# A change to a kernel

A Trainium2 kernel in raw Bass. Each change is traced through the code before it is run; then its result is given, and at the end why.

## The inputs

The reference program's inputs, by name, type and shape:

~~~text
x: float32 [6250, 128]
src: int32 [200000]
dst: int32 [200000]
edge_attr_128: float32 [200000, 128]
L0_gnn_W: float32 [128, 128]
L0_gnn_att_src: float32 [4, 32]
L0_gnn_att_dst: float32 [4, 32]
L0_gnn_bias: float32 [128]
L1_gnn_We: float32 [128, 128]
L1_gnn_be: float32 [128]
L1_gnn_W1: float32 [256, 128]
L1_gnn_b1: float32 [128]
L1_gnn_W2: float32 [128, 128]
L1_gnn_b2: float32 [128]
~~~

## The kernel

This version passes the check below. Parts that the changes do not touch are left out, as marked.

~~~python
import concourse.bass as bass
from concourse import mybir
from contextlib import ExitStack
FP32 = mybir.dt.float32
INT32 = mybir.dt.int32
ALU = mybir.AluOpType
ACT = mybir.ActivationFunctionType
N = 6250
E = 200000
C = 128
H = 4
F = C // H
SLOPE = 0.2
EPS = 1e-5
NP = 125
NT = N // NP
SPLIT = 112
J = 16
GE = 128 * J
NG = -(-E // GE)
LAST = E - GE
DUP = (NG * GE - E) // J
assert DUP * J == NG * GE - E and NG % 2 == 0 and NP * NT == N
WIN = 128
NPAD = N + 150
BIG = 1e30
FAR = 1e6
NX = 48
assert NX >= N // WIN and NX % 2 == 0
DUMMY = N
TAB = C + H + 1
TW = TAB + H
ST = TAB + C
def gnn_kernel(nc, x, src, dst, attr, W, att_src, att_dst, bias0, We, be, W1, b1, W2, b2, out):
    ctx = ExitStack()
    with ctx:
        def sb(name, shape, dt=FP32):
            return ctx.enter_context(nc.sbuf_tensor(name, shape, dt))
        def sem(name):
            return ctx.enter_context(nc.semaphore(name))
        def dram(name, shape):
            return nc.dram_tensor(name, shape, FP32, kind="Internal").ap()
        table0 = dram("table0", [N, TAB])
        table1 = dram("table1", [N, C])
        dlogit = dram("dlogit", [NPAD, H])
        peak = dram("peak", [NPAD, H])
        sums0 = dram("sums0", [NPAD, ST])
        sums1 = dram("sums1", [NPAD, C])
        xs = sb("xs", [128, NT, C])
        tab = sb("tab", [128, NT, TW])
        big = sb("big", [128, NT * ST])
        V = [big[:, b * J * TAB:(b + 1) * J * TAB].rearrange("p (j c) -> p j c", c=TAB) for b in range(2)]
        o = 2 * J * TAB
        AT = [big[:, o + b * J * C:o + (b + 1) * J * C].rearrange("p (j c) -> p j c", c=C) for b in range(2)]
        o += 2 * J * C
        SEL = [big[:, o + b * J * WIN:o + (b + 1) * J * WIN].rearrange("p (j w) -> p j w", w=WIN)
               for b in range(2)]
        assert o + 2 * J * WIN <= NT * ST
        allsum = big[:, :].rearrange("p (t c) -> p t c", c=ST)
        zin = big[:, 0:NT * C].rearrange("p (t c) -> p t c", c=C)
        selT = sb("selT", [128, J * 128])
        dsti = sb("dsti", [128, NG, J], INT32)
        dd = sb("dd", [128, NG, J])
        drel = sb("drel", [128, NG, J])
# ... lines 65 to 71 left out
        idx = [sb(f"idx{b}", [128, J], INT32) for b in range(2)]
        iotaf = sb("iotaf", [128, 128])
        ident = sb("ident", [128, 128])
# ... lines 75 to 104 left out
        pre1 = sb("pre1", [128, H, J])
        pre2 = sb("pre2", [128, H, J])
        thru4 = [sb(f"thru4{b}", [128, H]) for b in range(2)]
        thruT = sb("thruT", [H, 128])
        tails = sb("tails", [H, 129])
        peaks = sb("peaks", [128, J, H + 1])
        pen = sb("pen", [128, 1])
        newold = [sb(f"newold{b}", [128, 2, H]) for b in range(2)]
        node = [sb(f"node{b}", [128, 3 * H]) for b in range(2)]
        fold = [sb(f"fold{b}", [128, H]) for b in range(2)]
        lin = sb("lin", [128, J, H])
        lre = sb("lre", [128, J, H])
        state = sb("state", [128, ST])
        nu = sb("nu", [128, 2 * H])
        fd = sb("fd", [128, H])
        def bank(name):
            return ctx.enter_context(nc.psum_tensor(name, [128, 512], FP32))
        pv = [bank(f"pv{b}") for b in range(2)]
        pa = [bank(f"pa{b}") for b in range(2)]
        pt = [bank(f"pt{b}") for b in range(2)]
        pc = bank("pc")
        pm = bank("pm")
        iotap = pc[:, 0:128]
        tailT = pm[0:H, 0:128]
        thruP = pm[0:H, 128:256]
        cback = pm[:, 256:256 + H]
        mg = pm[:, 264:264 + H + 1]
        lk = pm[:, 272:272 + 2 * H * J].rearrange("p (j c) -> p j c", c=2 * H)
        wps = pm[:, 400:400 + H * J].rearrange("p (j c) -> p j c", c=H)
        S = {}
        def s(name):
            if name not in S:
                S[name] = sem(name)
            return S[name]
        names = """x_in idx_dst consts_in ones_done ident_done iota_p
# ... lines 140 to 144 left out
            mnew_b nu_b node_b fd_b fold_b sttr stcp look lin_b lre_b zs_b zm_b w_b wp_b vw_b am_b vm_b
            ms_b mt_b mu_b merged
            sum_in den_r o_n o_b o_r x1_done ln2 y_ready tab1_done tab1_out zpad
            thru_c thru4_b chain beb_done i20 i21 g20 g21 sel2 vm2 z_load z_add z_store g2_started
            z_in zc_r zc_t zc_u zc_m zc_o out_w b2add""".split()
        for n_ in names:
            s(n_)
        block = ctx.enter_context(nc.Block())
        def nodes(ap, width_from, width_to):
            return ap[0:N, width_from:width_to].rearrange("(p t) c -> p t c", t=NT)
        def after(eng, sm, n, lag=0):
            if isinstance(n, int) and n - lag < 0:
                return
            eng.wait_ge(sm, n + (1 - lag))
        def after_dma(eng, sm, count):
            if isinstance(count, int) and count <= 0:
                return
            eng.wait_ge(sm, count * 16)
        def pairs(eng, body, first, count, peel_last=False):
            lo = first
            if first == 0:
                for b in range(2):
                    body(b, b, 0)
                lo = 1
            hi = first + count - (1 if peel_last else 0)
            with eng.Fori(lo, hi) as it:
                for b in range(2):
                    body(it * 2 + b, b, it)
            if peel_last:
                for b in range(2):
                    body(2 * hi + b, b, hi)
        @block.sync
        def _(sp):
# ... lines 178 to 201 left out
            sp.wait_ge(s("pad_z"), 1)
            pads = NPAD - N
            zero = init[:, H:H + 1]
            for ap, wd in ((dlogit, H), (peak, H), (sums0, ST), (sums1, C)):
                rows = ap[N:NPAD, :].rearrange("(p q) c -> p (q c)", p=75)
                n_el = pads // 75 * wd
                done = 0
                while done < n_el:
                    k = min(n_el - done, ST - C - H)
                    sp.dma_start(rows[:, done:done + k], init[0:75, H:H + k]).then_inc(s("pad_out"), 16)
                    done += k
            sp.wait_ge(s("tab_done"), 1)
            for lo, hi in ((0, SPLIT), (SPLIT, NP)):
                for ap, to, frm, wd in ((table0, 0, 0, TAB), (dlogit, 0, TAB, H), (peak, 0, C, H),
                                        (sums0, 0, 0, C)):
                    sp.dma_start(nodes(ap, to, to + wd)[lo:hi], tab[lo:hi, :, frm:frm + wd])\
                        .then_inc(s("tab_out"), 16)
                sp.dma_start(nodes(sums0, C, ST)[lo:hi],
                             init[lo:hi, :].rearrange("p (a c) -> p a c", a=1).to_broadcast([hi - lo, NT, ST - C]))\
                    .then_inc(s("tab_out"), 16)
            def load_edges(n, b, it, start):
                after_dma(sp, s(f"gat{b}"), it * J)
                sp.dma_start(idx[b][:, :], src[bass.DynSlice(start, GE)].rearrange("(p j) -> p j", j=J))\
                    .then_inc(s(f"idx{b}"), 16)
                after(sp, s("am_b"), n, 2)
                sp.dma_start(AT[b], attr[bass.DynSlice(start, GE), :].rearrange("(p j) c -> p j c", j=J))\
                    .then_inc(s(f"attr{b}"), 16)
            def load_peak(n, b, base):
                after_dma(sp, s("m_store"), n)
                sp.dma_start(newold[b][:, 1, :], peak[bass.DynSlice(base, WIN), :]).then_inc(s("st_load"), 16)
                sp.dma_start(node[b][:, 0:H], dlogit[bass.DynSlice(base, WIN), :]).then_inc(s("st_load"), 16)
            def store_peak(n, b, base):
                after(sp, s("mnew_b"), n)
                sp.dma_start(peak[bass.DynSlice(base, WIN), :], newold[b][:, 0, :]).then_inc(s("m_store"), 16)
            def update_sums(n, base):
                after_dma(sp, s("s_store"), n)
                sp.dma_start(state[:, :], sums0[bass.DynSlice(base, WIN), :]).then_inc(s("s_load"), 16)
                after(sp, s("merged"), n)
                sp.dma_start(sums0[bass.DynSlice(base, WIN), :], state[:, :]).then_inc(s("s_store"), 16)
            sp.wait_ge(s("base_i"), 1)
            sp.wait_ge(s("pad_out"), 16 * PADS)
            sp.wait_ge(s("tab_out"), 16 * 10)
            def base_of(g):
                return sp.value_load(basei[0:1, bass.DynSlice(g, 1)], min_val=0, max_val=N)
            def item(n, b, it):
                if isinstance(n, int) and n < 2:
                    load_edges(n, b, it, n * GE)
                base = base_of(n)
                load_peak(n, b, base)
                if not (isinstance(n, int) and n == 0):
                    update_sums(n - 1, base_of(n - 1))
                store_peak(n, b, base)
                if isinstance(n, int) and n + 2 >= NG - 1:
                    if n + 2 == NG - 1:
                        load_edges(n + 2, b, it + 1, LAST)
                elif isinstance(n, int) and n + 2 >= NG:
                    pass
                else:
                    load_edges(n + 2, b, it + 1, (n + 2) * GE)
# ... lines 261 to 276 left out
            def load_idx(n, b, it, start):
                after_dma(sp, s(f"g2{b}"), it * J)
                sp.dma_start(idx[b][:, :], src[bass.DynSlice(start, GE)].rearrange("(p j) -> p j", j=J))\
                    .then_inc(s(f"i2{b}"), 16)
            def update_z(n, base):
                after_dma(sp, s("z_store"), n)
                sp.dma_start(state[:, 0:C], sums1[bass.DynSlice(base, WIN), :]).then_inc(s("z_load"), 16)
                after(sp, s("z_add"), n)
                sp.dma_start(sums1[bass.DynSlice(base, WIN), :], state[:, 0:C]).then_inc(s("z_store"), 16)
# ... lines 286 to 288 left out
            def item2(n, b, it):
                if isinstance(n, int) and n + 2 >= NG - 1:
                    if n + 2 == NG - 1:
                        load_idx(n + 2, b, it + 1, LAST)
                elif not (isinstance(n, int) and n + 2 >= NG):
                    load_idx(n + 2, b, it + 1, (n + 2) * GE)
                update_z(n, base_of(n))
# ... lines 296 to 311 left out
        def _(pool):
# ... lines 313 to 321 left out
            for tl, _, _, _ in tiles:
                pool.memset(tl[:, :], 0.0).then_inc(s("pool_c"), 1)
            pool.memset(edgefix[:, :], 0.0).then_inc(s("pool_c"), 1)
            pool.memset(epsc[:, :], EPS).then_inc(s("pool_c"), 1)
            pool.memset(tails[:, :], -BIG).then_inc(s("pool_c"), 1)
            pool.wait_ge(s("pool_c"), 12)
            for tl, base, cm, pat in tiles:
                pool.affine_select(out=tl[:, :], in_=tl[:, :], compare_op=ALU.not_equal, fill=1.0,
                                   base=base, pattern=pat, channel_multiplier=cm).then_inc(s("pool_c"), 1)
            for c, base in ((0, 0), (1, -127)):
                pool.affine_select(out=edgefix[:, c:c + 1], in_=edgefix[:, c:c + 1], compare_op=ALU.not_equal,
                                   fill=-1.0, base=base, pattern=[[0, 1]], channel_multiplier=1)\
                    .then_inc(s("pool_c"), 1)
            def gather(b, it, rows, table, gat, ix, started):
                pool.wait_ge(s(f"{ix}{b}"), it * 16 + 16)
                pool.sem_inc(s(started), 1)
                for j in range(J):
                    pool.indirect_dma_start(
                        out=V[b][:, j, 0:rows], out_offset=None, in_=table,
                        in_offset=bass.IndirectOffsetOnAxis(ap=idx[b][:, j:j + 1], axis=0))\
                        .then_inc(s(f"{gat}{b}"), 16)
            pool.wait_ge(s("tab_out"), 16 * 10)
            def item(n, b, it):
                after(pool, s("vm_b"), n, 2)
                gather(b, it, TAB, table0, "gat", "idx", "g_started")
            pairs(pool, item, 0, NG // 2)
            pool.wait_ge(s("tab1_out"), 16 * 4)
            def item2(n, b, it):
                after(pool, s("vm2"), n, 2)
                gather(b, it, C, table1, "g2", "i2", "g2_started")
            pairs(pool, item2, 0, NG // 2)
        @block.scalar
        def _(act):
            def a(out_, in_, func, name, **kw):
                return nc.scalar.activation(out_, in_, func, **kw).then_inc(s(name), 1)
            act.wait_ge(s("pad_z"), 1)
            a(iotap, iotaf[:, :], ACT.Copy, "iota_p")
            act.wait_ge(s("w_t"), 2)
            a(wT[:, :], pt[0][:, 0:128], ACT.Copy, "w_tc")
            a(weT[:, :], pt[0][:, 128:256], ACT.Copy, "w_tc")
            act.wait_ge(s("w_aux"), 3)
            a(wcat[:, C:TW], pt[1][:, 0:2 * H + 1], ACT.Copy, "w_auxc")
            a(wew[:, :], pt[1][:, 128:256], ACT.Copy, "w_auxc")
            a(bew[:, :], pt[1][:, 256:384], ACT.Copy, "w_auxc")
            def standard_deviation(k):
                act.wait_ge(s("ln_a"), k)
                a(lnw[0:NP, 1, :], lnw[0:NP, 0, :], ACT.Sqrt, "ln_sq", bias=epsc[0:NP, 0:1])
            def normalised(t, b, k, lag_name):
                a(hb[b][0:NP, 0, :], xs[0:NP, bass.DynSlice(t, 1), :].rearrange("p a c -> p (a c)"),
                  ACT.Relu, "h_ready", scale=rstd[0:NP, bass.DynSlice(t, 1)],
                  bias=nmr[0:NP, bass.DynSlice(t, 1)])
            standard_deviation(1)
            act.wait_ge(s("ln_b"), 1)
            def node0(t, b, it):
                after(act, s("h_tr"), t, 2)
                normalised(t, b, 0, None)
            pairs(act, node0, 0, NT // 2)
            def item(n, b, it):
                n4 = n * 4
                after(act, s("thruT_b"), n)
                if not (isinstance(n, int) and n == 0):
                    act.wait_ge(s("tails_b"), n)
                a(thruT[:, :], thruP, ACT.Copy, "thru_c")
                after(act, s("look"), n, 1)
                for r in range(4):
                    act.wait_ge(s("sttr"), n4 + (r + 1))
                    a(selT[:, r * 512:(r + 1) * 512], pt[r % 2][:, :], ACT.Copy, "stcp")
                after(act, s("fd_b"), n)
                a(fold[b][:, :], fd[:, :], ACT.Exp, "fold_b")
                after(act, s("zm_b"), n)
                a(V[b][:, :, C:C + H], lre[:, :, :], ACT.Exp, "w_b")
                a(wps, lre[:, :, :], ACT.Exp, "wp_b")
            pairs(act, item, 0, NG // 2)
            standard_deviation(2)
            act.wait_ge(s("ln_b"), 2)
            def node1(t, b, it):
                n = t + NT
                act.wait_ge(s("h_tr"), n - 1)
                normalised(t, b, 1, None)
                a(hb[b][0:NP, 1, :], allsum[0:NP, bass.DynSlice(t, 1), TAB:ST].rearrange("p a c -> p (a c)"),
                  ACT.Copy, "y_ready")
            pairs(act, node1, 0, NT // 2)
            act.wait_ge(s("z_in"), 32)
            def node2(t, b, it):
                after(act, s("zc_t"), t, 2)
                a(hb[b][0:NP, 0, :], zin[0:NP, bass.DynSlice(t, 1), :].rearrange("p a c -> p (a c)"),
                  ACT.Copy, "zc_r")
                after(act, s("zc_t"), t)
                a(hT[b][:, 0, 0:NP], pt[b][:, 0:NP], ACT.Relu, "zc_u", bias=b1s[:, 0:1])
            pairs(act, node2, 0, NT // 2)
        @block.tensor
        def _(pe):
# ... lines 414 to 432 left out
            nc.tensor.matmul(pa[0][:, 256 + NG - 1:256 + NG], pick[2][:, :], dd[:, NG - 1, 0:1],
                             start=True, stop=True).then_inc(s("shifted"), 1)
            nc.tensor.matmul(pa[0][:, 384:384 + NG], pick[1][:, :], dd[:, :, J - 1], start=True, stop=True)\
                .then_inc(s("shifted"), 1)
            pe.wait_ge(s("w_auxc"), 3)
            def node0(t, b, it):
                after(pe, s("h_ready"), t)
                after(pe, s("h_trc"), t, 2)
                nc.tensor.transpose(pt[b][:, 0:NP], hb[b][0:NP, 0, :], ident[0:NP, 0:NP]).then_inc(s("h_tr"), 1)
                after(pe, s("h_trc"), t)
                after(pe, s("h_ev"), t, 2)
                nc.tensor.matmul(pv[b][0:NP, 0:TW], hT[b][:, 0, 0:NP], wcat[:, :], start=True, stop=True)\
                    .then_inc(s("h_mm"), 1)
            pairs(pe, node0, 0, NT // 2)
            def item(n, b, it):
                n4 = n * 4
                after(pe, s("thru4_b"), n)
                nc.tensor.transpose(thruP, thru4[b][:, :], ident[:, :]).then_inc(s("thruT_b"), 1)
                after(pe, s("sel_b"), n)
                for r in range(4):
                    if not (isinstance(n, int) and n4 + r - 1 <= 0):
                        pe.wait_ge(s("stcp"), n4 + (r - 1))
                    for q in range(4):
                        ins = nc.tensor.transpose(pt[r % 2][:, q * 128:(q + 1) * 128],
                                                  SEL[b][:, 4 * r + q, :], ident[:, :])
                    ins.then_inc(s("sttr"), 1)
                pe.wait_ge(s(f"attr{b}"), it * 16 + 16)
                after(pe, s("merged"), n, 2)
                for j in range(J):
                    ins = nc.tensor.matmul(pa[b][:, 0:C], SEL[b][:, j, :], AT[b][:, j, :],
                                           start=(j == 0), stop=(j == J - 1))
                ins.then_inc(s("am_b"), 1)
                after(pe, s("pre1_b"), n)
                nc.tensor.transpose(tailT, pre1[:, :, J - 1], ident[:, :]).then_inc(s("tailT_b"), 1)
                after(pe, s("tails_b"), n)
                nc.tensor.matmul(cback, tails[:, 0:128], ident[0:H, 0:H], start=True, stop=True).then_inc(s("cback_b"), 1)
                after(pe, s("pkl_b"), n)
                after(pe, s("pk_b"), n)
                for j in range(J):
                    ins = nc.tensor.matmul(mg, SEL[b][:, j, :], peaks[:, j, :],
                                           start=(j == 0), stop=(j == J - 1))
                ins.then_inc(s("mg_b"), 1)
                after(pe, s("node_b"), n)
                pe.wait_ge(s("stcp"), n4 + 4)
                for j in range(J):
                    ins = nc.tensor.matmul(lk[:, j, :], selT[:, j * 128:(j + 1) * 128], node[b][:, 0:2 * H],
                                           start=True, stop=True)
                ins.then_inc(s("look"), 1)
                after(pe, s("vw_b"), n)
                after(pe, s("w_b"), n)
                for j in range(J):
                    ins = nc.tensor.matmul(pv[b][:, 0:TAB], SEL[b][:, j, :], V[b][:, j, :],
                                           start=(j == 0), stop=(j == J - 1))
                ins.then_inc(s("vm_b"), 1)
            pairs(pe, item, 0, NG // 2)
            def node1(t, b, it):
                after(pe, s("y_ready"), t)
                n = t + NT
                pe.wait_ge(s("h_ready"), n + 1)
                pe.wait_ge(s("h_trc"), n - 1)
                nc.tensor.transpose(pt[b][:, 0:NP], hb[b][0:NP, 0, :], ident[0:NP, 0:NP])
                nc.tensor.transpose(pt[b][:, 128:128 + NP], hb[b][0:NP, 1, :], ident[0:NP, 0:NP])\
                    .then_inc(s("h_tr"), 1)
                pe.wait_ge(s("h_trc"), n + 1)
                pe.wait_ge(s("h_ev"), n - 1)
                nc.tensor.matmul(pv[b][0:NP, 0:C], hT[b][:, 0, 0:NP], w1a[:, :], start=True, stop=False)
                nc.tensor.matmul(pv[b][0:NP, 0:C], hT[b][:, 1, 0:NP], wew[:, :], start=False, stop=True)\
                    .then_inc(s("h_mm"), 1)
            pairs(pe, node1, 0, NT // 2)
            def item2(n, b, it):
                after(pe, s("sel2"), n)
                pe.wait_ge(s(f"g2{b}"), it * 16 * J + 16 * J)
                after(pe, s("z_add"), n, 2)
                for j in range(J):
                    ins = nc.tensor.matmul(pv[b][:, 0:C], SEL[b][:, j, :], V[b][:, j, 0:C],
                                           start=(j == 0), stop=(j == J - 1))
                ins.then_inc(s("vm2"), 1)
# ... lines 510 to 520 left out
        def _(dve):
            v = nc.vector
            count = [0]
            def link(ins):
                count[0] += 1
                ins.then_inc(s("chain"), 1)
                dve.wait_ge(s("chain"), count[0])
            def row(t3, t, lo, hi):
                return t3[0:NP, bass.DynSlice(t, 1), lo:hi].rearrange("p a c -> p (a c)")
# ... lines 530 to 551 left out
            v.tensor_copy(beb[:, :], bes[:, 0:1].to_broadcast([128, 128])).then_inc(s("beb_done"), 1)
# ... lines 553 to 576 left out
            for m in (cont[:, :, :], cin[:, :], thru[:, :]):
                v.tensor_scalar(m, m, -BIG, None, ALU.mult).then_inc(s("masks"), 1)
            v.tensor_tensor(drel[:, :, :], dd[:, :, :], firsts[:, :].rearrange("p (g a) -> p g a", a=1)
                            .to_broadcast([128, NG, J]), ALU.subtract).then_inc(s("masks"), 1)
            dve.wait_ge(s("masks"), 12)
            def node0(t, b, it):
                after(dve, s("h_tr"), t)
                after(dve, s("h_mm"), t, 2)
                v.tensor_copy(hT[b][:, 0, 0:NP], pt[b][:, 0:NP]).then_inc(s("h_trc"), 1)
                after(dve, s("h_mm"), t)
                v.tensor_copy(row(tab, t, 0, TW), pv[b][0:NP, 0:TW]).then_inc(s("h_ev"), 1)
            pairs(dve, node0, 0, NT // 2)
            dve.wait_ge(s("h_ev"), NT)
            v.memset(tab[0:NP, :, TAB - 1:TAB], 1.0).then_inc(s("tab_done"), 1)
            dve.wait_ge(s("iota_p"), 1)
            def select(n, b, name):
                v.tensor_tensor(SEL[b], iotap.rearrange("p (a w) -> p a w", a=1).to_broadcast([128, J, WIN]),
                                drel[:, bass.DynSlice(n, 1), :].rearrange("p a (j c) -> p (a j) c", c=1)
                                .to_broadcast([128, J, WIN]), ALU.is_equal).then_inc(s(name), 1)
            def merge(n, b):
                dve.wait_ge(s("s_load"), n * 16 + 16)
                after(dve, s("fold_b"), n)
                st4 = state[:, 0:C].rearrange("p (h f) -> p h f", f=F)
                v.tensor_tensor(st4, st4, fold[b][:, :].rearrange("p (h a) -> p h a", a=1)
                                .to_broadcast([128, H, F]), ALU.mult).then_inc(s("ms_b"), 1)
                v.tensor_tensor(state[:, C:C + H], state[:, C:C + H], fold[b][:, :], ALU.mult)\
                    .then_inc(s("mt_b"), 1)
                after(dve, s("am_b"), n)
                v.tensor_tensor(state[:, TAB:ST], state[:, TAB:ST], pa[b][:, 0:C], ALU.add)\
                    .then_inc(s("mu_b"), 1)
                after(dve, s("vm_b"), n)
                after(dve, s("ms_b"), n)
                after(dve, s("mt_b"), n)
                after(dve, s("mu_b"), n)
                v.tensor_tensor(state[:, 0:TAB], state[:, 0:TAB], pv[b][:, 0:TAB], ALU.add)\
                    .then_inc(s("merged"), 1)
            def item(n, b, it):
                after(dve, s("vm_b"), n, 2)
                select(n, b, "sel_b")
                after(dve, s("thruT_b"), n, 1)
                v.tensor_copy(thru4[b][:, :], thru[:, bass.DynSlice(n, 1)].to_broadcast([128, H]))\
                    .then_inc(s("thru4_b"), 1)
                v.tensor_copy(cont4[:, :, :], cont[:, bass.DynSlice(n, 1), :].to_broadcast([128, H, J]))\
                    .then_inc(s("cont_b"), 1)
                if not (isinstance(n, int) and n == 0):
                    merge(n - 1, 1 - b)
                dve.wait_ge(s(f"gat{b}"), it * 16 * J + 16 * J)
                v.tensor_copy(logit[:, :, :], V[b][:, :, C:C + H].rearrange("p j h -> p h j"))\
                    .then_inc(s("log_b"), 1)
# ... lines 626 to 628 left out
                v.tensor_tensor_scan(pre1[:, :, :].rearrange(flat), cont4[:, :, :].rearrange(flat),
                                     logit[:, :, :].rearrange(flat), -BIG, ALU.add, ALU.max)\
                    .then_inc(s("pre1_b"), 1)
                after(dve, s("thru_c"), n)
                after(dve, s("tailT_b"), n)
                v.tensor_tensor_scan(tails[:, 1:129], thruT[:, :], tailT, -BIG, ALU.add, ALU.max)\
                    .then_inc(s("tails_b"), 1)
                after(dve, s("cback_b"), n)
                v.scalar_tensor_tensor(out=logit[:, :, 0], in0=cback, scalar=cin[:, bass.DynSlice(n, 1)],
                                       in1=logit[:, :, 0], op0=ALU.add, op1=ALU.max).then_inc(s("carry_b"), 1)
                after(dve, s("carry_b"), n)
                v.tensor_tensor_scan(pre2[:, :, :].rearrange(flat), cont4[:, :, :].rearrange(flat),
                                     logit[:, :, :].rearrange(flat), -BIG, ALU.add, ALU.max)\
                    .then_inc(s("pre2_b"), 1)
                last = isl[:, bass.DynSlice(n, 1), :].rearrange("p a (j c) -> p (a j) c", c=1)
                v.tensor_copy(peaks[:, :, H:H + 1], last).then_inc(s("pkl_b"), 1)
                after(dve, s("pre2_b"), n)
                v.tensor_tensor(peaks[:, :, 0:H], pre2[:, :, :].rearrange("p h j -> p j h"),
                                last.to_broadcast([128, J, H]), ALU.mult).then_inc(s("pk_b"), 1)
                after(dve, s("mg_b"), n)
                v.tensor_scalar(pen[:, :], mg[:, H:H + 1], -1.0, BIG, ALU.add, ALU.mult).then_inc(s("pen_b"), 1)
                dve.wait_ge(s("st_load"), n * 32 + 32)
                after(dve, s("pen_b"), n)
                v.scalar_tensor_tensor(out=newold[b][:, 0, :], in0=mg[:, 0:H], scalar=pen[:, 0:1],
                                       in1=newold[b][:, 1, :], op0=ALU.add, op1=ALU.max)\
                    .then_inc(s("mnew_b"), 1)
                after(dve, s("mnew_b"), n)
                v.tensor_tensor(nu[:, :].rearrange("p (a h) -> p a h", h=H), newold[b][:, :, :],
                                node[b][:, 0:H].rearrange("p (a h) -> p a h", a=1).to_broadcast([128, 2, H]),
                                ALU.add).then_inc(s("nu_b"), 1)
                after(dve, s("nu_b"), n)
                v.scalar_tensor_tensor(out=node[b][:, H:3 * H], in0=nu[:, :], scalar=SLOPE, in1=nu[:, :],
                                       op0=ALU.mult, op1=ALU.max).then_inc(s("node_b"), 1)
                after(dve, s("node_b"), n)
                v.tensor_tensor(fd[:, :], node[b][:, 2 * H:3 * H], node[b][:, H:2 * H], ALU.subtract)\
                    .then_inc(s("fd_b"), 1)
                after(dve, s("look"), n)
                v.tensor_tensor(lin[:, :, :], V[b][:, :, C:C + H], lk[:, :, 0:H], ALU.add).then_inc(s("lin_b"), 1)
                after(dve, s("lin_b"), n)
                v.scalar_tensor_tensor(out=lre[:, :, :], in0=lin[:, :, :], scalar=SLOPE, in1=lin[:, :, :],
                                       op0=ALU.mult, op1=ALU.max).then_inc(s("lre_b"), 1)
                after(dve, s("lre_b"), n)
                v.tensor_tensor(lin[:, :, :], lre[:, :, :], lk[:, :, H:2 * H], ALU.subtract)\
                    .then_inc(s("zs_b"), 1)
                after(dve, s("zs_b"), n)
                v.tensor_scalar(lre[:, :, :], lin[:, :, :], 0.0, None, ALU.min).then_inc(s("zm_b"), 1)
                after(dve, s("wp_b"), n)
                v4 = V[b][:, :, 0:C].rearrange("p j (h f) -> p j h f", f=F)
                v.tensor_tensor(v4, v4, wps.rearrange("p j (h a) -> p j h a", a=1)
                                .to_broadcast([128, J, H, F]), ALU.mult).then_inc(s("vw_b"), 1)
            pairs(dve, item, 0, NG // 2)
            merge(NG - 1, 1)
            dve.wait_ge(s("sum_in"), 32)
# ... lines 682 to 692 left out
            def node1(t, b, it):
                n = t + NT
                dve.wait_ge(s("h_tr"), n + 1)
                dve.wait_ge(s("h_mm"), n - 1)
                v.tensor_copy(hT[b][:, :, 0:NP], pt[b][:, 0:256].rearrange("p (a c) -> p a c", a=2)[:, :, 0:NP])\
                    .then_inc(s("h_trc"), 1)
                dve.wait_ge(s("h_mm"), n + 1)
                v.scalar_tensor_tensor(out=row(tab, t, 0, C), in0=bew[0:NP, :],
                                       scalar=row(allsum, t, TAB - 1, TAB), in1=pv[b][0:NP, 0:C],
                                       op0=ALU.mult, op1=ALU.add).then_inc(s("h_ev"), 1)
# ... lines 703 to 707 left out
            def item2(n, b, it):
                after(dve, s("vm2"), n, 2)
                select(n, b, "sel2")
                dve.wait_ge(s("z_load"), n * 16 + 16)
                after(dve, s("vm2"), n)
                v.tensor_tensor(state[:, 0:C], state[:, 0:C], pv[b][:, 0:C], ALU.add).then_inc(s("z_add"), 1)
            pairs(dve, item2, 0, NG // 2)
            dve.wait_ge(s("b2add"), 1)
            def node2(t, b, it):
                after(dve, s("zc_m"), t)
                v.tensor_tensor(row(tab, t, 0, C), pv[b][0:NP, 0:C], row(xs, t, 0, C), ALU.add)\
                    .then_inc(s("zc_o"), 1)
            pairs(dve, node2, 0, NT // 2)
CONSTS = 1 + 2 * H + 4 + 2 + 2
PADS = 0
for _wd in (H, H, ST, C):
    PADS += -(-((NPAD - N) // 75 * _wd) // (ST - C - H))
_INS = ['x', 'src', 'dst', 'edge_attr_128', 'L0_gnn_W', 'L0_gnn_att_src', 'L0_gnn_att_dst', 'L0_gnn_bias',
        'L1_gnn_We', 'L1_gnn_be', 'L1_gnn_W1', 'L1_gnn_b1', 'L1_gnn_W2', 'L1_gnn_b2']
def kernel(**inputs):
# ... lines 728 to 733 left out
    for name in _INS:
        a = _np.ascontiguousarray(inputs[name])
        arrays[f"in_{name}_dram"] = a
        args.append(nc.dram_tensor(f"in_{name}_dram", a.shape, _mybir.dt.from_np(a.dtype), kind="ExternalInput").ap())
    args.append(nc.dram_tensor("out_0_dram", (N, C), _mybir.dt.float32, kind="ExternalOutput").ap())
# ... lines 739 to 742 left out
~~~

## The check

Each version is built for the chip and then run in the instruction-level simulator with its race detector on. The run must end, and the outputs must be finite and agree with the reference within bounds. A version can fail by a data race, a semaphore race, a deadlock, NaN or inf, wrong values, a read of memory that it has not written, or a refusal by the build. The simulator fills memory that was never written with NaN and refuses most reads of bytes that still belong to an earlier tile.

## Change 1, to the kernel above

~~~diff
--- before.py
+++ after.py
@@ -3,8 +3,10 @@
 from contextlib import ExitStack
 FP32 = mybir.dt.float32
 INT32 = mybir.dt.int32
+BF16 = mybir.dt.bfloat16
 ALU = mybir.AluOpType
 ACT = mybir.ActivationFunctionType
+AX = mybir.AxisListType
 N = 6250
 E = 200000
 C = 128
@@ -30,6 +32,9 @@
 DUMMY = N
 TAB = C + H + 1
 TW = TAB + H
+NK = 3
+DL = H + NK * H // 2
+QUART = J // 4
 ST = TAB + C
 def gnn_kernel(nc, x, src, dst, attr, W, att_src, att_dst, bias0, We, be, W1, b1, W2, b2, out):
     ctx = ExitStack()
@@ -42,7 +47,7 @@
             return nc.dram_tensor(name, shape, FP32, kind="Internal").ap()
         table0 = dram("table0", [N, TAB])
         table1 = dram("table1", [N, C])
-        dlogit = dram("dlogit", [NPAD, H])
+        dlogit = dram("dlogit", [NPAD, DL])
         peak = dram("peak", [NPAD, H])
         sums0 = dram("sums0", [NPAD, ST])
         sums1 = dram("sums1", [NPAD, C])
@@ -58,7 +63,11 @@
         assert o + 2 * J * WIN <= NT * ST
         allsum = big[:, :].rearrange("p (t c) -> p t c", c=ST)
         zin = big[:, 0:NT * C].rearrange("p (t c) -> p t c", c=C)
-        selT = sb("selT", [128, J * 128])
+        selH = sb("selH", [128, J, WIN], BF16)
+        selT = sb("selT", [128, J * 128], BF16)
+        identH = sb("identH", [128, 128], BF16)
+        dlog = sb("dlog", [128, NT, DL])
+        dres = sb("dres", [128, NT, H])
         dsti = sb("dsti", [128, NG, J], INT32)
         dd = sb("dd", [128, NG, J])
         drel = sb("drel", [128, NG, J])
@@ -107,10 +116,17 @@
         thru4 = [sb(f"thru4{b}", [128, H]) for b in range(2)]
         thruT = sb("thruT", [H, 128])
         tails = sb("tails", [H, 129])
-        peaks = sb("peaks", [128, J, H + 1])
+        pkf = sb("pkf", [128, J, H])
+        pkr = sb("pkr", [128, J, H])
+        peaks = sb("peaks", [128, J, NK * H + 1], BF16)
+        mgs = sb("mgs", [128, H])
+        shr = sb("shr", [128, H])
+        lks = sb("lks", [128, J, 2 * H])
         pen = sb("pen", [128, 1])
         newold = [sb(f"newold{b}", [128, 2, H]) for b in range(2)]
-        node = [sb(f"node{b}", [128, 3 * H]) for b in range(2)]
+        node = [sb(f"node{b}", [128, DL + NK * H // 2 + 2 * H]) for b in range(2)]
+        SH = DL + NK * H // 2
+        parts = [node[b][:, H:SH].bitcast(BF16) for b in range(2)]
         fold = [sb(f"fold{b}", [128, H]) for b in range(2)]
         lin = sb("lin", [128, J, H])
         lre = sb("lre", [128, J, H])
@@ -128,8 +144,9 @@
         tailT = pm[0:H, 0:128]
         thruP = pm[0:H, 128:256]
         cback = pm[:, 256:256 + H]
-        mg = pm[:, 264:264 + H + 1]
-        lk = pm[:, 272:272 + 2 * H * J].rearrange("p (j c) -> p j c", c=2 * H)
+        mg = pm[:, 264:264 + NK * H + 1]
+        lk = pc[:, 128:128 + 2 * NK * H * J].rearrange("p (j c) -> p j c", c=2 * NK * H)
+        ptH = [pt[b][:, :].bitcast(BF16) for b in range(2)]
         wps = pm[:, 400:400 + H * J].rearrange("p (j c) -> p j c", c=H)
         S = {}
         def s(name):
@@ -145,7 +162,7 @@
             mnew_b nu_b node_b fd_b fold_b sttr stcp look lin_b lre_b zs_b zm_b w_b wp_b vw_b am_b vm_b
             ms_b mt_b mu_b merged
             sum_in den_r o_n o_b o_r x1_done ln2 y_ready tab1_done tab1_out zpad
-            thru_c thru4_b chain beb_done i20 i21 g20 g21 sel2 vm2 z_load z_add z_store g2_started
+            thru_c selh_b pkf_b pr_b pk1_b pk2_b mgs_b sh0_b sr_b sh1_b sh2_b lks_b dl thru4_b chain beb_done i20 i21 g20 g21 sel2 vm2 z_load z_add z_store g2_started
             z_in zc_r zc_t zc_u zc_m zc_o out_w b2add""".split()
         for n_ in names:
             s(n_)
@@ -202,7 +219,7 @@
             sp.wait_ge(s("pad_z"), 1)
             pads = NPAD - N
             zero = init[:, H:H + 1]
-            for ap, wd in ((dlogit, H), (peak, H), (sums0, ST), (sums1, C)):
+            for ap, wd in ((dlogit, DL), (peak, H), (sums0, ST), (sums1, C)):
                 rows = ap[N:NPAD, :].rearrange("(p q) c -> p (q c)", p=75)
                 n_el = pads // 75 * wd
                 done = 0
@@ -212,8 +229,8 @@
                     done += k
             sp.wait_ge(s("tab_done"), 1)
             for lo, hi in ((0, SPLIT), (SPLIT, NP)):
-                for ap, to, frm, wd in ((table0, 0, 0, TAB), (dlogit, 0, TAB, H), (peak, 0, C, H),
-                                        (sums0, 0, 0, C)):
+                sp.dma_start(nodes(dlogit, 0, DL)[lo:hi], dlog[lo:hi, :, :]).then_inc(s("tab_out"), 16)
+                for ap, to, frm, wd in ((table0, 0, 0, TAB), (peak, 0, C, H), (sums0, 0, 0, C)):
                     sp.dma_start(nodes(ap, to, to + wd)[lo:hi], tab[lo:hi, :, frm:frm + wd])\
                         .then_inc(s("tab_out"), 16)
                 sp.dma_start(nodes(sums0, C, ST)[lo:hi],
@@ -229,7 +246,7 @@
             def load_peak(n, b, base):
                 after_dma(sp, s("m_store"), n)
                 sp.dma_start(newold[b][:, 1, :], peak[bass.DynSlice(base, WIN), :]).then_inc(s("st_load"), 16)
-                sp.dma_start(node[b][:, 0:H], dlogit[bass.DynSlice(base, WIN), :]).then_inc(s("st_load"), 16)
+                sp.dma_start(node[b][:, 0:DL], dlogit[bass.DynSlice(base, WIN), :]).then_inc(s("st_load"), 16)
             def store_peak(n, b, base):
                 after(sp, s("mnew_b"), n)
                 sp.dma_start(peak[bass.DynSlice(base, WIN), :], newold[b][:, 0, :]).then_inc(s("m_store"), 16)
@@ -332,18 +349,20 @@
                 pool.affine_select(out=edgefix[:, c:c + 1], in_=edgefix[:, c:c + 1], compare_op=ALU.not_equal,
                                    fill=-1.0, base=base, pattern=[[0, 1]], channel_multiplier=1)\
                     .then_inc(s("pool_c"), 1)
-            def gather(b, it, rows, table, gat, ix, started):
+            def gather(b, it, rows, table, gat, ix, started, n=None):
                 pool.wait_ge(s(f"{ix}{b}"), it * 16 + 16)
                 pool.sem_inc(s(started), 1)
                 for j in range(J):
+                    if n is not None and j % QUART == 0 and not (isinstance(n, int) and n < 2):
+                        pool.wait_ge(s("vm_b"), n * 4 + (j // QUART - 7))
+                        pool.sem_inc(s(started), 1)
                     pool.indirect_dma_start(
                         out=V[b][:, j, 0:rows], out_offset=None, in_=table,
                         in_offset=bass.IndirectOffsetOnAxis(ap=idx[b][:, j:j + 1], axis=0))\
                         .then_inc(s(f"{gat}{b}"), 16)
             pool.wait_ge(s("tab_out"), 16 * 10)
             def item(n, b, it):
-                after(pool, s("vm_b"), n, 2)
-                gather(b, it, TAB, table0, "gat", "idx", "g_started")
+                gather(b, it, TAB, table0, "gat", "idx", "g_started", n)
             pairs(pool, item, 0, NG // 2)
             pool.wait_ge(s("tab1_out"), 16 * 4)
             def item2(n, b, it):
@@ -356,6 +375,8 @@
                 return nc.scalar.activation(out_, in_, func, **kw).then_inc(s(name), 1)
             act.wait_ge(s("pad_z"), 1)
             a(iotap, iotaf[:, :], ACT.Copy, "iota_p")
+            act.wait_ge(s("pool_c"), 20)
+            a(identH[:, :], ident[:, :], ACT.Copy, "iota_p")
             act.wait_ge(s("w_t"), 2)
             a(wT[:, :], pt[0][:, 0:128], ACT.Copy, "w_tc")
             a(weT[:, :], pt[0][:, 128:256], ACT.Copy, "w_tc")
@@ -377,20 +398,22 @@
                 normalised(t, b, 0, None)
             pairs(act, node0, 0, NT // 2)
             def item(n, b, it):
-                n4 = n * 4
+                after(act, s("sel_b"), n)
+                after(act, s("mg_b"), n, 1)
+                a(selH[:, :, :], SEL[b], ACT.Copy, "selh_b")
                 after(act, s("thruT_b"), n)
                 if not (isinstance(n, int) and n == 0):
                     act.wait_ge(s("tails_b"), n)
                 a(thruT[:, :], thruP, ACT.Copy, "thru_c")
                 after(act, s("look"), n, 1)
-                for r in range(4):
-                    act.wait_ge(s("sttr"), n4 + (r + 1))
-                    a(selT[:, r * 512:(r + 1) * 512], pt[r % 2][:, :], ACT.Copy, "stcp")
+                for r in range(2):
+                    act.wait_ge(s("sttr"), n * 2 + (r + 1))
+                    a(selT[:, r * 1024:(r + 1) * 1024], ptH[r], ACT.Copy, "stcp")
                 after(act, s("fd_b"), n)
                 a(fold[b][:, :], fd[:, :], ACT.Exp, "fold_b")
                 after(act, s("zm_b"), n)
+                a(wps, lre[:, :, :], ACT.Exp, "wp_b")
                 a(V[b][:, :, C:C + H], lre[:, :, :], ACT.Exp, "w_b")
-                a(wps, lre[:, :, :], ACT.Exp, "wp_b")
             pairs(act, item, 0, NG // 2)
             standard_deviation(2)
             act.wait_ge(s("ln_b"), 2)
@@ -445,45 +468,48 @@
                     .then_inc(s("h_mm"), 1)
             pairs(pe, node0, 0, NT // 2)
             def item(n, b, it):
-                n4 = n * 4
+                def attribute_sums(lo, hi):
+                    for j in range(lo, hi):
+                        ins = nc.tensor.matmul(pa[b][:, 0:C], SEL[b][:, j, :], AT[b][:, j, :],
+                                               start=(j == 0), stop=(j == J - 1))
+                    return ins
                 after(pe, s("thru4_b"), n)
                 nc.tensor.transpose(thruP, thru4[b][:, :], ident[:, :]).then_inc(s("thruT_b"), 1)
-                after(pe, s("sel_b"), n)
-                for r in range(4):
-                    if not (isinstance(n, int) and n4 + r - 1 <= 0):
-                        pe.wait_ge(s("stcp"), n4 + (r - 1))
-                    for q in range(4):
-                        ins = nc.tensor.transpose(pt[r % 2][:, q * 128:(q + 1) * 128],
-                                                  SEL[b][:, 4 * r + q, :], ident[:, :])
+                after(pe, s("selh_b"), n)
+                for r in range(2):
+                    if not (isinstance(n, int) and n == 0):
+                        pe.wait_ge(s("stcp"), n * 2 + (r - 1))
+                    for q in range(8):
+                        ins = nc.tensor.transpose(ptH[r][:, q * 128:(q + 1) * 128],
+                                                  selH[:, 8 * r + q, :], identH[:, :])
                     ins.then_inc(s("sttr"), 1)
-                pe.wait_ge(s(f"attr{b}"), it * 16 + 16)
-                after(pe, s("merged"), n, 2)
-                for j in range(J):
-                    ins = nc.tensor.matmul(pa[b][:, 0:C], SEL[b][:, j, :], AT[b][:, j, :],
-                                           start=(j == 0), stop=(j == J - 1))
-                ins.then_inc(s("am_b"), 1)
                 after(pe, s("pre1_b"), n)
                 nc.tensor.transpose(tailT, pre1[:, :, J - 1], ident[:, :]).then_inc(s("tailT_b"), 1)
                 after(pe, s("tails_b"), n)
-                nc.tensor.matmul(cback, tails[:, 0:128], ident[0:H, 0:H], start=True, stop=True).then_inc(s("cback_b"), 1)
+                nc.tensor.matmul(cback, tails[:, 0:128], ident[0:H, 0:H], start=True, stop=True)\
+                    .then_inc(s("cback_b"), 1)
+                pe.wait_ge(s(f"attr{b}"), it * 16 + 16)
+                after(pe, s("merged"), n, 2)
+                attribute_sums(0, J // 2)
                 after(pe, s("pkl_b"), n)
-                after(pe, s("pk_b"), n)
+                after(pe, s("pk2_b"), n)
                 for j in range(J):
-                    ins = nc.tensor.matmul(mg, SEL[b][:, j, :], peaks[:, j, :],
-                                           start=(j == 0), stop=(j == J - 1))
+                    ins = nc.tensor.matmul(mg, selH[:, j, :], peaks[:, j, :], start=(j == 0), stop=(j == J - 1))
                 ins.then_inc(s("mg_b"), 1)
-                after(pe, s("node_b"), n)
-                pe.wait_ge(s("stcp"), n4 + 4)
+                attribute_sums(J // 2, J).then_inc(s("am_b"), 1)
+                after(pe, s("sh2_b"), n)
+                pe.wait_ge(s("stcp"), n * 2 + 2)
                 for j in range(J):
-                    ins = nc.tensor.matmul(lk[:, j, :], selT[:, j * 128:(j + 1) * 128], node[b][:, 0:2 * H],
+                    ins = nc.tensor.matmul(lk[:, j, :], selT[:, j * 128:(j + 1) * 128], parts[b],
                                            start=True, stop=True)
                 ins.then_inc(s("look"), 1)
-                after(pe, s("vw_b"), n)
                 after(pe, s("w_b"), n)
-                for j in range(J):
-                    ins = nc.tensor.matmul(pv[b][:, 0:TAB], SEL[b][:, j, :], V[b][:, j, :],
-                                           start=(j == 0), stop=(j == J - 1))
-                ins.then_inc(s("vm_b"), 1)
+                for q in range(4):
+                    pe.wait_ge(s("vw_b"), n * 4 + (q + 1))
+                    for j in range(q * QUART, (q + 1) * QUART):
+                        ins = nc.tensor.matmul(pv[b][:, 0:TAB], SEL[b][:, j, :], V[b][:, j, :],
+                                               start=(j == 0), stop=(j == J - 1))
+                    ins.then_inc(s("vm_b"), 1)
             pairs(pe, item, 0, NG // 2)
             def node1(t, b, it):
                 after(pe, s("y_ready"), t)
@@ -587,12 +613,33 @@
                 v.tensor_copy(row(tab, t, 0, TW), pv[b][0:NP, 0:TW]).then_inc(s("h_ev"), 1)
             pairs(dve, node0, 0, NT // 2)
             dve.wait_ge(s("h_ev"), NT)
+            dl = tab[0:NP, :, TAB:TW]
+            dp = [dlog[0:NP, :, H:DL].bitcast(BF16)[:, :, k * H:(k + 1) * H] for k in range(NK)]
+            v.tensor_copy(dlog[0:NP, :, 0:H], dl).then_inc(s("dl"), 1)
+            v.tensor_copy(dp[0], dl).then_inc(s("dl"), 1)
+            dve.wait_ge(s("dl"), 2)
+            v.tensor_tensor(dres[0:NP, :, :], dl, dp[0], ALU.subtract).then_inc(s("dl"), 1)
+            dve.wait_ge(s("dl"), 3)
+            v.tensor_copy(dp[1], dres[0:NP, :, :]).then_inc(s("dl"), 1)
+            dve.wait_ge(s("dl"), 4)
+            v.tensor_tensor(dp[2], dres[0:NP, :, :], dp[1], ALU.subtract).then_inc(s("dl"), 1)
+            dve.wait_ge(s("dl"), 5)
             v.memset(tab[0:NP, :, TAB - 1:TAB], 1.0).then_inc(s("tab_done"), 1)
             dve.wait_ge(s("iota_p"), 1)
             def select(n, b, name):
                 v.tensor_tensor(SEL[b], iotap.rearrange("p (a w) -> p a w", a=1).to_broadcast([128, J, WIN]),
                                 drel[:, bass.DynSlice(n, 1), :].rearrange("p a (j c) -> p (a j) c", c=1)
                                 .to_broadcast([128, J, WIN]), ALU.is_equal).then_inc(s(name), 1)
+            def split(n, full, rest, part, sems):
+                known, s_rest, *s_part = sems
+                after(dve, s(known), n)
+                v.tensor_copy(part[0], full).then_inc(s(s_part[0]), 1)
+                after(dve, s(s_part[0]), n)
+                v.tensor_tensor(rest, full, part[0], ALU.subtract).then_inc(s(s_rest), 1)
+                after(dve, s(s_rest), n)
+                v.tensor_copy(part[1], rest).then_inc(s(s_part[1]), 1)
+                after(dve, s(s_part[1]), n)
+                v.tensor_tensor(part[2], rest, part[1], ALU.subtract).then_inc(s(s_part[2]), 1)
             def merge(n, b):
                 dve.wait_ge(s("s_load"), n * 16 + 16)
                 after(dve, s("fold_b"), n)
@@ -604,22 +651,21 @@
                 after(dve, s("am_b"), n)
                 v.tensor_tensor(state[:, TAB:ST], state[:, TAB:ST], pa[b][:, 0:C], ALU.add)\
                     .then_inc(s("mu_b"), 1)
-                after(dve, s("vm_b"), n)
+                dve.wait_ge(s("vm_b"), n * 4 + 4)
                 after(dve, s("ms_b"), n)
                 after(dve, s("mt_b"), n)
                 after(dve, s("mu_b"), n)
                 v.tensor_tensor(state[:, 0:TAB], state[:, 0:TAB], pv[b][:, 0:TAB], ALU.add)\
                     .then_inc(s("merged"), 1)
             def item(n, b, it):
-                after(dve, s("vm_b"), n, 2)
+                if not (isinstance(n, int) and n < 2):
+                    dve.wait_ge(s("vm_b"), n * 4 - 4)
                 select(n, b, "sel_b")
                 after(dve, s("thruT_b"), n, 1)
                 v.tensor_copy(thru4[b][:, :], thru[:, bass.DynSlice(n, 1)].to_broadcast([128, H]))\
                     .then_inc(s("thru4_b"), 1)
                 v.tensor_copy(cont4[:, :, :], cont[:, bass.DynSlice(n, 1), :].to_broadcast([128, H, J]))\
                     .then_inc(s("cont_b"), 1)
-                if not (isinstance(n, int) and n == 0):
-                    merge(n - 1, 1 - b)
                 dve.wait_ge(s(f"gat{b}"), it * 16 * J + 16 * J)
                 v.tensor_copy(logit[:, :, :], V[b][:, :, C:C + H].rearrange("p j h -> p h j"))\
                     .then_inc(s("log_b"), 1)
@@ -641,15 +687,23 @@
                                      logit[:, :, :].rearrange(flat), -BIG, ALU.add, ALU.max)\
                     .then_inc(s("pre2_b"), 1)
                 last = isl[:, bass.DynSlice(n, 1), :].rearrange("p a (j c) -> p (a j) c", c=1)
-                v.tensor_copy(peaks[:, :, H:H + 1], last).then_inc(s("pkl_b"), 1)
+                v.tensor_copy(peaks[:, :, NK * H:NK * H + 1], last).then_inc(s("pkl_b"), 1)
                 after(dve, s("pre2_b"), n)
-                v.tensor_tensor(peaks[:, :, 0:H], pre2[:, :, :].rearrange("p h j -> p j h"),
-                                last.to_broadcast([128, J, H]), ALU.mult).then_inc(s("pk_b"), 1)
+                v.tensor_tensor(pkf[:, :, :], pre2[:, :, :].rearrange("p h j -> p j h"),
+                                last.to_broadcast([128, J, H]), ALU.mult).then_inc(s("pkf_b"), 1)
+                split(n, pkf[:, :, :], pkr[:, :, :], [peaks[:, :, k * H:(k + 1) * H] for k in range(NK)],
+                      ("pkf_b", "pr_b", "pk_b", "pk1_b", "pk2_b"))
+                if not (isinstance(n, int) and n == 0):
+                    merge(n - 1, 1 - b)
                 after(dve, s("mg_b"), n)
-                v.tensor_scalar(pen[:, :], mg[:, H:H + 1], -1.0, BIG, ALU.add, ALU.mult).then_inc(s("pen_b"), 1)
+                v.tensor_scalar(pen[:, :], mg[:, NK * H:NK * H + 1], -1.0, BIG, ALU.add, ALU.mult)\
+                    .then_inc(s("pen_b"), 1)
+                v.tensor_reduce(mgs[:, :], mg[:, 0:NK * H].rearrange("p (k h) -> p h k", h=H),
+                                AX.X, ALU.add).then_inc(s("mgs_b"), 1)
                 dve.wait_ge(s("st_load"), n * 32 + 32)
                 after(dve, s("pen_b"), n)
-                v.scalar_tensor_tensor(out=newold[b][:, 0, :], in0=mg[:, 0:H], scalar=pen[:, 0:1],
+                after(dve, s("mgs_b"), n)
+                v.scalar_tensor_tensor(out=newold[b][:, 0, :], in0=mgs[:, :], scalar=pen[:, 0:1],
                                        in1=newold[b][:, 1, :], op0=ALU.add, op1=ALU.max)\
                     .then_inc(s("mnew_b"), 1)
                 after(dve, s("mnew_b"), n)
@@ -657,25 +711,33 @@
                                 node[b][:, 0:H].rearrange("p (a h) -> p a h", a=1).to_broadcast([128, 2, H]),
                                 ALU.add).then_inc(s("nu_b"), 1)
                 after(dve, s("nu_b"), n)
-                v.scalar_tensor_tensor(out=node[b][:, H:3 * H], in0=nu[:, :], scalar=SLOPE, in1=nu[:, :],
+                v.scalar_tensor_tensor(out=node[b][:, SH:SH + 2 * H], in0=nu[:, :], scalar=SLOPE, in1=nu[:, :],
                                        op0=ALU.mult, op1=ALU.max).then_inc(s("node_b"), 1)
-                after(dve, s("node_b"), n)
-                v.tensor_tensor(fd[:, :], node[b][:, 2 * H:3 * H], node[b][:, H:2 * H], ALU.subtract)\
+                split(n, node[b][:, SH:SH + H], shr[:, :],
+                      [parts[b][:, (NK + k) * H:(NK + k + 1) * H] for k in range(NK)],
+                      ("node_b", "sr_b", "sh0_b", "sh1_b", "sh2_b"))
+                v.tensor_tensor(fd[:, :], node[b][:, SH + H:SH + 2 * H], node[b][:, SH:SH + H], ALU.subtract)\
                     .then_inc(s("fd_b"), 1)
                 after(dve, s("look"), n)
-                v.tensor_tensor(lin[:, :, :], V[b][:, :, C:C + H], lk[:, :, 0:H], ALU.add).then_inc(s("lin_b"), 1)
+                v.tensor_reduce(lks[:, :, :].rearrange("p j (g h) -> p (j g) h", h=H),
+                                lk.rearrange("p j (g k h) -> p (j g) h k", k=NK, h=H), AX.X, ALU.add)\
+                    .then_inc(s("lks_b"), 1)
+                after(dve, s("lks_b"), n)
+                v.tensor_tensor(lin[:, :, :], V[b][:, :, C:C + H], lks[:, :, 0:H], ALU.add).then_inc(s("lin_b"), 1)
                 after(dve, s("lin_b"), n)
                 v.scalar_tensor_tensor(out=lre[:, :, :], in0=lin[:, :, :], scalar=SLOPE, in1=lin[:, :, :],
                                        op0=ALU.mult, op1=ALU.max).then_inc(s("lre_b"), 1)
                 after(dve, s("lre_b"), n)
-                v.tensor_tensor(lin[:, :, :], lre[:, :, :], lk[:, :, H:2 * H], ALU.subtract)\
+                v.tensor_tensor(lin[:, :, :], lre[:, :, :], lks[:, :, H:2 * H], ALU.subtract)\
                     .then_inc(s("zs_b"), 1)
                 after(dve, s("zs_b"), n)
                 v.tensor_scalar(lre[:, :, :], lin[:, :, :], 0.0, None, ALU.min).then_inc(s("zm_b"), 1)
                 after(dve, s("wp_b"), n)
-                v4 = V[b][:, :, 0:C].rearrange("p j (h f) -> p j h f", f=F)
-                v.tensor_tensor(v4, v4, wps.rearrange("p j (h a) -> p j h a", a=1)
-                                .to_broadcast([128, J, H, F]), ALU.mult).then_inc(s("vw_b"), 1)
+                for q in range(4):
+                    js = slice(q * QUART, (q + 1) * QUART)
+                    v4 = V[b][:, js, 0:C].rearrange("p j (h f) -> p j h f", f=F)
+                    v.tensor_tensor(v4, v4, wps[:, js, :].rearrange("p j (h a) -> p j h a", a=1)
+                                    .to_broadcast([128, QUART, H, F]), ALU.mult).then_inc(s("vw_b"), 1)
             pairs(dve, item, 0, NG // 2)
             merge(NG - 1, 1)
             dve.wait_ge(s("sum_in"), 32)
@@ -720,7 +782,7 @@
             pairs(dve, node2, 0, NT // 2)
 CONSTS = 1 + 2 * H + 4 + 2 + 2
 PADS = 0
-for _wd in (H, H, ST, C):
+for _wd in (DL, H, ST, C):
     PADS += -(-((NPAD - N) // 75 * _wd) // (ST - C - H))
 _INS = ['x', 'src', 'dst', 'edge_attr_128', 'L0_gnn_W', 'L0_gnn_att_src', 'L0_gnn_att_dst', 'L0_gnn_bias',
         'L1_gnn_We', 'L1_gnn_be', 'L1_gnn_W1', 'L1_gnn_b1', 'L1_gnn_W2', 'L1_gnn_b2']
~~~

### Trace

1. Hunks in the diff's order.
- Constants: NK=3, DL=4+6=10, QUART=4. `dlogit` becomes [6400, 10].
- SBUF: new `selH`, `identH` (bf16), `dlog`, `dres`, `pkf`, `pkr`, `mgs`, `shr`, `lks`; `selT` and `peaks` become bf16; `node[b]` is 24 wide; `parts[b]` is a bf16 view.
- PSUM: `mg` is pm 264:277, `lk` moves to pc 128:512, `ptH` is a bf16 view of pt.
- SP: pads, table stores and the `node` load use DL.
- Pool: gathers wait on `vm_b` by quarter.
- ACT: `identH`, `selH`, two `stcp` copies; `wp_b` goes before `w_b`.
- PE: bf16 transposes, split attribute sums, `vm_b` four times per item.
- DVE: three-way bf16 splits, `merge` later, `tensor_reduce` for `mg` and `lk`, `vw_b` four times. PADS uses DL.

2. Space. `selT` falls from 8192 to 4096 bytes and `selH` adds 4096. The rest adds about 4.5 KiB: `dlog` 2000, `dres` 800, `pkf`+`pkr` 512, `lks` 512, `identH` 256, small ones. The largest printed tensors (`big` 52200, `tab` 27400, `xs` 25600) sit far below 208 KiB. In PSUM, `lk` has 16·24=384 columns, 128+384=512, exactly the bank's end. `ptH` is 1024 bf16 = 2048 bytes.

3. Do the `parts` columns line up? SH=16, so `node[b][:, H:SH]` is 12 fp32, or 24 bf16. The DMA writes columns 0:10, giving bf16 parts 0..11; the split writes `(NK+k)*H`, parts 12..23, waited by `sh2_b`. The slopes go to 16:24. `fd` is 20:24 minus 16:20, old minus new as before. All bytes read by `lk` have writers.

4. Who writes `dlog`? Columns 0:4 and three bf16 parts (fp32 columns 4:10), each raising `dl`, and `tab_done` follows `dve.wait_ge(s("dl"), 5)`. The stores number 5 per half, so `tab_out` reaches 160. The DL pad is 20 elements, one DMA, and PADS computes the same count.

5. Precision. Each value is split into three bf16 pieces, 24 bits together; the selector holds 0 and 1; matmuls accumulate in fp32. `mgs` and `lks` add the pieces. `mg[:, 12:13]` keeps the count for `pen`. In `lk`, `(g k h)` gives g stride 12 and j stride 24, so (j g) merges. A non-last peak is 0 times a finite number, so no NaN.

6. Legality. The transposes take bf16 in and write bf16 to PSUM, which the Trainium skill on PSUM permits; it warns that 1- and 2-byte elements are written in pairs. Here each output is 128 contiguous elements starting at q·256 bytes, so every pair is an aligned word. ACT reads bf16 from PSUM, which is allowed. Each `tensor_reduce` has one PSUM input and an fp32 SBUF output. ACT's PSUM write `wps` stays fp32.

7. `identH`. ACT waits `pool_c` 20, then writes it. The tile list and early `pool_c` increments are left out, so the total 12+tiles+2 cannot be formed. PE reads `identH` after `selh_b`, a later ACT instruction on a strict FIFO. The second `iota_p` increment comes after the `iotap` copy, so DVE's wait for 1 is met only by the right one.

8. Does `selH` get overwritten early? Item n writes it after `sel_b` n and `mg_b` ≥ n. PE's transposes of n-1 precede `mg` n-1, so both readers are done. SEL[b] for n+2 waits `vm_b` ≥ 4(n+2)-4 = 4(n+1), all quarters of n; PE waited `selh_b` n before those.

9. `selT` and `ptH` counts. Item 0: no waits, `sttr` 1 and 2, `stcp` 1 and 2. Item 1: r=0 waits `stcp` 1, r=1 waits 2. Item 97: 193 and 194. ACT waits `sttr` 2n+1, 2n+2 and `look` n before overwriting `selT`; `lk` waits `stcp` 2n+2. Every reuse is covered.

10. Gather quarters. For n=2, waits are `vm_b` 1, 2, 3, 4; for n=50, 193..196; for n=97, 381..384. Value 4(n-2)+q+1 is quarter q of item n-2. PE had waited `w_b` and `vw_b` for that quarter, so the ACT write and the DVE write precede the DMA. `g_started` is raised more often; no printed line waits on it, and its possible readers are left out.

11. The `wp_b`/`w_b` swap. DVE starts scaling after `wp_b` while ACT may still write V columns 128:132; DVE touches 0:128. Both engines read `lre`. DVE rewrites `lre` in n+1 only after `look` n+1, and PE waited `w_b` n earlier, so the slower read is finished.

12. Late `merge`. In item n, DVE merges n-1 after `pk2_b`. It needs `fold_b` n-1, `am_b` n-1, `vm_b` 4n and `s_load`; SP issues that load before waiting `mnew_b` n. PE item n needs `merged` ≥ n-1, supplied in DVE item n-1, before it touches pa[b] and pv[b]. DVE reads pa[1-b] meanwhile. The tail call waits `vm_b` 392 = 98·4. No cycle appears.

13. Does `lk` in pc meet `iotap` reads? `select` n ends before `sel_b` n, which leads by `selh_b` to PE; `lk` n comes later, and DVE waits `look` n before its next `select`. The bank is never shared at one time.

14. What did the removed `stcp` waits carry? Formerly r=3 waited `stcp` 4n+2, and ACT does those copies after reading `thruP`. Now PE waits only for item n-1's copies before `nc.tensor.transpose(tailT, ...)`. Can `tailT` (pm, partitions 0:4, columns 0:128) be written while ACT reads `thruP` (pm, same partitions, columns 128:256)? DVE waits `thru_c` only after `pre1_b` in the printed lines, so no printed edge orders them. Lines 626 to 628 are left out. The bytes are disjoint, so no data is at stake, but the bank and quadrant are shared, and the Trainium skill on PSUM calls simultaneous access a collision.

15. How close is it in time? After `selh_b` ACT does a 128-element copy, about 0.3 µs. PE does 16 transposes of 128 columns after the same signal, at 56 to 107 ns each, so at least 0.9 µs, and also waits `pre1_b`. ACT's other waits (`thruT_b` n, `tails_b` from n-1) are already met. Actual overlap is unlikely; a checker that demands an explicit edge per bank would object.

16. Other pm users. `cback` and `mg` follow `tails_b`, hence `thru_c`. `wps` is written after `zm_b` and read before the next `thru4_b`. DVE reads `mg` before `sh2_b`, and PE works in pa meanwhile. These stay ordered.

17. `peaks` n+1 is rewritten after DVE waited `mg_b` n. The `node` DMA for n waits the store of n-1, hence `mnew_b` n-1, which DVE issues after `look` n-2. AT[b] reload waits `am_b`, now raised at the end of the second half.

18. Weighing. Bytes, counts and splits close. The riskiest new access is the `tailT` transpose beside ACT's `thruP` read; no wait closes it, but the addresses are disjoint and the sixteen transposes after `after(pe, s("selh_b"), n)` keep them apart in time. Unprinted `pool_c` counts are a smaller risk. The forecast is a pass, with a bank conflict as the main alternative.

Verdict before the run: it passes the check (chance of passing: 70 in 100).

### Result

The version failed with a data race.

~~~text
PsumBankConflict: PSUM bank conflict (core 0): PE WRITE(pm) and the earlier Activation READ(pm) both use PSUM bank 7, partitions 0-31, and nothing orders them: the earlier instruction is Activation instruction #60 and engine PE is only synchronized with Activation instructions through #59.
Prior Instruction I-1273 : ACT Activation wait:S[thruT_b]>=1 out=[dt.float32@thruT_set:[[128, 4], [1, 128]]] in=[dt.float32@pm_set+128:[[512, 4], [1, 128]], 0, 1, 0] func=ActivationFunctionType.Copy  update:S[thru_c]++1
Current Instruction I-1541 :  PE Matmult wait:S[pre1_b]>=1 out=[dt.float32@pm_set:[[512, 4], [1, 128]]] in=[dt.float32@ident_set:[[128, 128], [1, 128]], dt.float32@pre1_set+15:[[64, 128], [16, 4]]] start_tensor_calc=True stop_tensor_calc=True is_transpose=True tile_size=(128, 32) tile_position=(0, 0)  update:S[tailT_b]++1
~~~

## Trying a fix

Step 14 found it: Activation #60 is the `thruP` read raising `thru_c`; the PE write is `tailT`, in the same bank 7, partitions 0-31. Through #59 matches `selh_b`, one copy earlier. PE itself must wait for `thru_c` there; no other printed `pm` write lacks such an edge.

~~~diff
--- before.py
+++ after.py
@@ -485,4 +485,5 @@
                     ins.then_inc(s("sttr"), 1)
                 after(pe, s("pre1_b"), n)
+                after(pe, s("thru_c"), n)
                 nc.tensor.transpose(tailT, pre1[:, :, J - 1], ident[:, :]).then_inc(s("tailT_b"), 1)
                 after(pe, s("tails_b"), n)
~~~

For item n the new wait asks for n+1 increments of `thru_c`, one per item, so the `thruP` read ends before `tailT` is written. ACT needs only `selh_b` work, `thruT_b` n and the previous `tails_b`, all supplied earlier, so no cycle forms. No space or count changes. The remaining risk is a hidden fault later in the loop, perhaps over ACT and DVE writing interleaved columns of `V`; a pass is more likely. Chance of passing: 77 in 100.

The patched version passed the check.

The pass confirms that one wait on `thru_c` removes the conflict; the patched version was not run on a chip. It cures the fault, adding just that edge: the `tailT` transpose may no longer overlap the `thruP` read, and the change otherwise stays whole. "PE itself must wait" is too strong: a DVE wait for `thru_c` before the scan that raises `pre1_b` would also order the pair. The check asked for no other edit.

## Why change 1 failed

The Trainium skill on PSUM counts simultaneous access by two engines to one bank and quadrant as a collision, even at disjoint columns. Before the change, r=2 already waited `stcp` 4n+1, a copy that ACT issued after the `thruP` copy, so that wait ordered the read too. In the failing version the two r passes wait at most for `stcp` 2n, copies of item n-1, so nothing forbids overlap. The sixteen transposes make it unlikely, by estimate alone; if the two accesses do meet on a chip, the read can return wrong data.

The trace in hindsight. Step 14 reached the exact pair and the lost `stcp` protection, and cited the rule by bank and quadrant. It nevertheless said "no data is at stake", although a collision can spoil a read even when the columns are disjoint.

Step 15 set estimated durations against a missing edge and left "a checker that demands an explicit edge per bank would object" as an aside. The check is stated to include a race detector, and item 0 alone settles it: both r passes skip `stcp`, so PE is ordered after ACT's work only through `selh_b`.

Step 18 went wrong: it let that estimate stand for an edge with "keep them apart in time" and forecast a pass although no printed edge orders the pair. The patched version passed with nothing else altered.

To carry over. When waits that guarded buffer reuse are renumbered or dropped, list which earlier instructions of the signalling engine they also covered, and check each later PSUM access by another engine, read or write, against theirs by bank and quadrant. Estimated durations do not supply an ordering edge.
